# A change to a kernel

A Trainium2 kernel in raw Bass. Each change is traced through the code before it is run; then its result is given, and at the end why.

## The inputs

From the reference program:

~~~python
kernel_name = 'mk_adaln_d2_jaxref_r8_339e1a'
~~~

The reference program's inputs, by name, type and shape:

~~~text
L0_attn_x: float32 [2, 1024, 128]
L0_attn_W_in: float32 [512, 128]
L0_attn_conv_w: float32 [256, 4]
L0_attn_conv_b: float32 [256]
L0_attn_W_x: float32 [96, 256]
L0_attn_W_dt: float32 [256, 64]
L0_attn_b_dt: float32 [256]
L0_attn_A_log: float32 [256, 16]
L0_attn_D_param: float32 [256]
L0_attn_W_out: float32 [128, 256]
L0_ffn_router_w: float32 [8, 128]
L0_ffn_w1: float32 [8, 512, 128]
L0_ffn_b1: float32 [8, 512]
L0_ffn_w2: float32 [8, 128, 512]
L0_ffn_b2: float32 [8, 128]
L0_c: float32 [2, 128]
L0_wmod: float32 [128, 768]
L1_attn_rms_weight: float32 [128]
L1_attn_w_A: float32 [128, 128]
L1_attn_b_A: float32 [128]
L1_attn_w_x: float32 [128, 128]
L1_attn_w_sidegate: float32 [128, 128]
L1_attn_w_output: float32 [128, 128]
L1_attn_w_o: float32 [128, 128]
L1_ffn_router_w: float32 [16, 128]
L1_ffn_router_bias: float32 [16]
L1_ffn_bank_mag: float32 [16, 128, 256]
L1_ffn_bank_freq: float32 [16, 128, 256]
L1_ffn_bank_phase: float32 [16, 256]
L1_ffn_bank_down: float32 [16, 256, 128]
L1_ffn_norm_w: float32 [128]
L1_c: float32 [2, 128]
L1_wmod: float32 [128, 768]
~~~

## The kernel

This version passes the check below. Parts that the changes do not touch are left out, as marked.

~~~python
from contextlib import ExitStack
import concourse.bass as bass
from concourse import mybir
F32 = mybir.dt.float32
BF16 = mybir.dt.bfloat16
I32 = mybir.dt.int32
ALU = mybir.AluOpType
ACT = mybir.ActivationFunctionType
AX = mybir.AxisListType.X
P = 128
BATCH = 2
T = 2048
NTILE = T // P
CHUNK = 512
NCHUNK = T // CHUNK
CT = CHUNK // P
SEQ = T // BATCH
C = 128
DIN = 256
ND = DIN // P
NS = 16
TAPS = 4
PAD = TAPS - 1
R = 64
E0, F0 = 8, 512
# ... lines 26 to 36 stand in the diff
LN_EPS = 1e-5
RMS_EPS1 = 1e-5
RMS_EPS2 = 1e-6
# ... lines 40 to 46 left out
TP, C_BANK, Y_BANK = 0, 0, 6
DECAY = (1, 2, 5)
FRONT, BACK = 3, 4
# ... lines 50 to 55 left out
TAB = 96
BRING, CRING = 3, 3
def columns(widths):
    at, out = 0, {}
# ... lines 60 to 67 left out
def adaln_two_layers(nc, x, consts, vecs, w_in, conv_rows, w_x, w_dt, w_out, w1, b1, w2, b2, wmod,
                     w4, wo, mf, phase, down, norm_w, rbias1, out):
    h_dram = [nc.dram_tensor(f"h_dram{l}", (T + 1, C), F32, kind="Internal").ap() for l in range(2)]
# ... lines 71 to 76 left out
    with ctx:
        start_at = 16512
        top = [start_at]
        def place(name, shape, dt=F32, at=None):
            size = 2 if dt == BF16 else 4
            for s in shape[1:]:
                size *= s
            begin = top[0] if at is None else at
            end = begin + (size + 31) // 32 * 32
            if at is None:
                top[0] = end
            assert end <= 229344, (name, end)
            return nc.alloc_sbuf_tensor_at(name, shape, dt, offset=begin), end
        def put(name, shape, dt=F32):
            return place(name, shape, dt)[0]
        def sem(name):
            return ctx.enter_context(nc.semaphore(name))
# ... lines 94 to 100 left out
        mod = put("mod", [P, 2, BATCH, 6, C])
# ... lines 102 to 117 left out
        rows_i = put("rows_i", [P, 2, ST1], I32)
# ... lines 119 to 124 left out
        tile_i = put("tile_i", [P, 2, ST1], I32)
        sc_at = top[0]
        sc_wide = put("sc_wide", [P, 2 * BATCH, P])
        zero_s, e = place("zero_s", [P, C], at=sc_at)
        ones_c, e = place("ones_c", [P, P], at=e)
        diag_g, e = place("diag_g", [P, BATCH, P], at=e)
        modT = put("modT", [P, BATCH, 4])
        modT0 = put("modT0", [P, BATCH, 2])
# ... lines 133 to 149 stand in the diff
        gateT, e = place("gateT", [P, T], at=e)
        scanT, e = place("scanT", [P, T], at=e)
        sq1, e = place("sq1", [P, CHUNK], at=e)
        xnT, e = place("xnT", [P, NCHUNK, CHUNK], at=e)
        assert e <= m_at
        freq, e = place("freq", [P, ST1, H1], at=f0_at)
        assert e <= m_at
        y1 = [None, None]
        y1[0], e = place("y1a", [P, NTILE, C], at=f0_at)
# ... lines 159 to 161 left out
        assert e <= m_at
# ... lines 163 to 169 left out
        wmod_s, _ = place("wmod_s", [P, 2, 6 * C], at=e)
# ... lines 171 to 180 left out
        wout_s, _ = place("wout_s", [P, ND, C], at=e1)
        prod, e = place("prod", [P, RING, ND, CHUNK], at=e)
        carry, e = place("carry", [P, ND, NS], at=e)
        yT, _ = place("yT", [P, ND, CHUNK], at=route_at + E1 * NTILE * 4)
# ... lines 185 to 189 left out
        m_end = e
        mf_s, e = place("mf_s", [P, E1, 2 * H1], at=m_at)
        phase_s, e = place("phase_s", [P, E1, H1], at=e)
# ... lines 193 to 201 stand in the diff
        y0 = [None, None]
        y0[0], e = place("y0a", [P, NTILE, C], at=e)
        y0[1], e = place("y0b", [P, NTILE, C], at=e)
# ... lines 205 to 220 left out
        xl1, e = place("xl1", [P, XR, C], at=h_at)
# ... lines 222 to 229 left out
        ps = ctx.enter_context(nc.psum_tensor("ps", [P, 8, CHUNK], F32))
        def bank(b, n=1):
            return ps[:, b, :] if n == 1 else ps[:, b:b + n, :]
# ... lines 233 to 235 left out
        def decay_of(g, d):
            return bank(DECAY[(2 * g + d) % 3])
# ... lines 238 to 244 left out
        def dt_bank(d):
            return (FRONT, BACK)[d]
        def out_bank(c):
            return BACK if c + 1 < NCHUNK else FRONT
        def z_bank(c, d):
# ... lines 250 to 271 stand in the diff
            sp.dma_start(vec[:, :], vecs).then_inc(S["in_small"], 16)
            sp.dma_start(cst[:, :], consts).then_inc(S["in_small"], 16)
            for c in range(NCHUNK):
                sp.dma_start(x_tok[:, c * CT:(c + 1) * CT, :], x_rows[:, c * CT:(c + 1) * CT, :]).then_inc(S["in_x"], 16)
            sp.dma_start(wmod_s[:, :, :], wmod).then_inc(S["in_wmod"], 16)
            for dst, src in ((win_s[:, :], w_in), (convr_s[:, :, :], conv_rows.partition_broadcast(P)),
                             (wx_s[:, :, :], w_x), (wdt_s[:, :], w_dt), (wout_s[:, :, :], w_out)):
                sp.dma_start(dst, src).then_inc(S["in_ssm"], 16)
# ... lines 280 to 286 stand in the diff
            sp.sem_inc(S["xt_ps1"], 2)
            sp.sem_inc(S["dn_sb1"], 2)
            def save_rows(l, c):
                if l == 0:
                    sp.wait_ge(S["h_ready"], NCHUNK + c + 1)
                else:
                    sp.wait_ge(S["rows1"], c + 1)
                rows = h_dram[l][1 + c * CHUNK:1 + (c + 1) * CHUNK, :].rearrange("(t p) c -> p t c", p=P)
                sp.dma_start(rows, h_tok[:, c * CT:(c + 1) * CT, :]).then_inc(S[f"h_saved{l}"], 16)
            sp.wait_ge(S["zeros_set"], 1)
            for l in range(2):
                sp.dma_start(h_dram[l][0:1, :], zero_s[0:1, :]).then_inc(S[f"h_saved{l}"], 16)
            for c in range(NCHUNK):
                sp.wait_ge(S["bcf_ready"], c + 1)
                sp.dma_start(b_rows[c], bc_f[:, c % 2, :]).then_inc(S["b_rows_saved"], 16)
                sp.wait_ge(S["b_rows_saved"], 16 * (c + 1))
                for k in range(c * NS // 2, (c + 1) * NS // 2):
                    n = 2 * k - c * NS
                    if k >= BRING:
                        sp.wait_ge(S["bu_ready"], 2 * (k - BRING + 1))
                    sp.dma_start(b_sb[:, k % BRING, :, :], b_rows[c, n:n + 2, :].partition_broadcast(P)).then_inc(b_loaded[k % BRING], 16)
# ... lines 308 to 314 stand in the diff
            save_rows(0, NCHUNK - 2)
            save_rows(0, NCHUNK - 1)
# ... lines 317 to 333 stand in the diff
                save_rows(1, c)
            sp.wait_ge(S["up_sb1"], ST1 + GT)
            sp.dma_start(down_s[:, :, :, :], down).then_inc(S["in_down"], 16)
            for c in range(NCHUNK):
                load_rows(1, ST1, c, y1)
            for c in range(NCHUNK):
                sp.wait_ge(S["o_final"], c + 1)
                sp.dma_start(out_rows[:, c * CT:(c + 1) * CT, :], x_tok[:, c * CT:(c + 1) * CT, :]).then_inc(S["stored"], 16)
            sp.wait_ge(S["stored"], 16 * NCHUNK)
        @block.gpsimd
        def _(pool):
            chain = [0]
            def then(ins):
# ... lines 347 to 357 stand in the diff
                                        ys[:, j % XR, :], None).then_inc(saved[j % XR], 16)
            def weigh_tiles(l, st):
                for k in range(2):
                    ks = slice(k * NTILE, (k + 1) * NTILE)
                    pool.wait_ge(S["j_hot_ready"], 2 * l + k + 1)
                    nc.gpsimd.tensor_tensor(j_rows[:, k, 0:st, :], j_hot[:, k, 0:st, :],
                                            cst[:, K["jiota"]][:, ks].unsqueeze(1).broadcast_to([P, st, NTILE]),
# ... lines 365 to 375 left out
            pool.wait_ge(S["mod_ps"], 2 * BATCH)
            pool.memset(zero_s[0:1, :], 0.0).then_inc(S["zeros_set"], 1)
# ... lines 378 to 399 left out
            def router_rows(l, c, turned, count, done):
                h = h_tok[:, c * CT:(c + 1) * CT, :]
                wide = lambda k: mod[:, l, c // 2, k, :].unsqueeze(1).broadcast_to([P, CT, C])
                pool.wait_ge(S[turned], count)
                then(nc.gpsimd.tensor_tensor(h, h, wide(CB), ALU.mult))
                nc.gpsimd.tensor_tensor(h, h, wide(SB), ALU.add).then_inc(S[done], 1)
            for k in range(PAIRS):
                inputs(2 * k)
                inputs(2 * k + 1)
                if k:
                    products(2 * k - 1)
# ... lines 411 to 423 stand in the diff
                then(nc.gpsimd.tensor_scalar(ln_rs[:, c, :], ln_mv[:, c, :, 1], LN_EPS, None, ALU.add))
                then(nc.gpsimd.tensor_tensor(ln_rs[:, c, :], ln_rs[:, c, :], eps_s[:, 3:4].broadcast_to([P, CT]), ALU.pow))
# ... lines 426 to 432 stand in the diff
            weigh_first(1)
            inverse_std(0, "ln1", "rs1")
            weigh_first(2)
# ... lines 436 to 443 left out
            inverse_std(3, "ln2", "rs2")
            router_rows(1, 1, "t2_ps", 2, "rows1")
            router_rows(1, 2, "t2_ps", 3, "rows1")
# ... lines 447 to 453 stand in the diff
        def _(act):
            chain = [0]
            def then(ins):
                chain[0] += 1
                ins.then_inc(S["act_chain"], 1)
                act.wait_ge(S["act_chain"], chain[0])
            LOG_EXP, SILU_TANH_SIN, SIGMOID = "natural_log_exp_and_others", "silu_and_others", "sigmoid_and_others"
            def rstd(s, c):
                act.wait_ge(S["ln_stats"], s * NCHUNK + c + 1)
                if s == 0:
                    then(nc.scalar.activation(ln_rs[:, c, :], ln_m2[:, c, :], ACT.Ln, bias=vec_eps(LN_EPS), scale=1.0 / C))
# ... lines 465 to 469 left out
            act.wait_ge(S["in_small"], 32)
            act.wait_ge(S["consts_b"], 6)
            nc.scalar.activation(sc_wide[:, :, :], vec[:, V["c"]].unsqueeze(2).broadcast_to([P, 2 * BATCH, P]), ACT.Silu).then_inc(S["mod_silu"], 1)
# ... lines 473 to 476 left out
            def columns_first(c):
                act.wait_ge(S["hT_ps"], c + 1)
                act.wait_ge(S["pad_zeroed"], 1)
                nc.scalar.activation(chunk_of(hT, c), bank(TP), ACT.Copy).then_inc(S["hT_sb"], 1)
            def z_copy(c, d):
# ... lines 482 to 484 left out
                nc.scalar.activation(zsT[:, c % 2, d, :], bank(z_bank(c, d)), ACT.Copy).then_inc(S["z_raw"], 1)
            def conv_copy(c, d):
                act.wait_ge(S["conv_ps"], 2 * c + d + 1)
                nc.scalar.activation(xcT[:, c % 2, d, :], bank(conv_bank(c, d)), ACT.Identity,
                                     bias=conv_b[:, d:d + 1]).then_inc(S["xc_raw"], 1)
# ... lines 490 to 498 left out
            def low_and_rows(c):
# ... lines 500 to 503 left out
                nc.scalar.activation(dtlow[:, :], ps[0:R, b, :], ACT.Copy).then_inc(S["dtlow_sb"], 1)
                nc.scalar.activation(bc_f[:, c % 2, :], ps[R:R + 2 * NS, b, :], ACT.Copy).then_inc(S["bcf_ready"], 1)
# ... lines 506 to 531 left out
            def normed_rows(c):
                act.wait_ge(S["rs1"], c + 1)
                for t in range(CT):
                    ins = nc.scalar.activation(h_tok[:, c * CT + t, :], x_tok[:, c * CT + t, :], ACT.Identity,
                                               bias=ln_nmr[:, c, t:t + 1], scale=ln_rs[:, c, t:t + 1])
                ins.then_inc(S["xhat1"], 1)
            def columns_out(c):
# ... lines 539 to 542 left out
                nc.scalar.activation(hR[:, :], bank(BACK), ACT.Identity, bias=modT0[:, b, 1:2], scale=modT0[:, b, 0:1]).then_inc(S["hT_sb"], 1)
# ... lines 544 to 558 left out
            act.wait_ge(S["modT_ps"], 1)
# ... lines 560 to 583 left out
            nc.scalar.activation(route[:, 8, 0:E0 * NTILE], route[:, 8, 0:E0 * NTILE], ACT.Exp).then_inc(S["pick_exp_done"], 1)
            def weigh_rows(l, st):
                for k in range(2):
                    act.wait_ge(S["j_hot_ready"], 2 * l + k + 1)
# ... lines 588 to 611 stand in the diff
            nc.scalar.activation(phase_s[:, :, :], phase_s[:, :, :], ACT.Identity, bias=eps_s[:, 2:3], scale=1.0 / (2 * PI)).then_inc(S["phase_done"], 1)
            act.preload_act_table_set(LOG_EXP)
            def normed(c, rs_done, counted, done):
                act.wait_ge(S[rs_done], counted + c + 1)
                for t in range(CT):
                    ins = nc.scalar.activation(h_tok[:, c * CT + t, :], x_tok[:, c * CT + t, :], ACT.Identity,
                                               bias=ln_nmr[:, c, t:t + 1], scale=ln_rs[:, c, t:t + 1])
                ins.then_inc(S[done], 1)
            def columns_in(c):
                b = c // 2
                act.wait_ge(S["t1_ps"], c + 1)
                act.wait_ge(S["prep_done"], 1)
                nc.scalar.activation(chunk_of(hT, c), bank(XT1), ACT.Identity, bias=modT[:, b, 1:2], scale=modT[:, b, 0:1]).then_inc(S["hT1"], 1)
                if c:
                    act.wait_ge(S["ss_ps"], c)
                nc.scalar.activation(sq1[:, :], bank(XT1), ACT.Square, bias=modT[:, b, 1:2], scale=modT[:, b, 0:1]).then_inc(S["sq1"], 1)
# ... lines 628 to 631 left out
            def sigmoids(c):
                cs = slice(c * CHUNK, (c + 1) * CHUNK)
                act.wait_ge(S["p4_ps"], 4 * c + 2)
                nc.scalar.activation(sideT[:, cs], bank(PS), ACT.Sigmoid).then_inc(S["p4_side"], 1)
                act.wait_ge(S["p4_ps"], 4 * c + 3)
                nc.scalar.activation(aT[:, cs], bank(PA), ACT.Sigmoid, bias=vec[:, V["ba"]]).then_inc(S["p4_a"], 1)
                act.wait_ge(S["p4_ps"], 4 * c + 4)
                nc.scalar.activation(gateT[:, cs], bank(PG), ACT.Sigmoid).then_inc(S["p4_gate"], 1)
            def columns_router(c):
                b = c // 2
                act.wait_ge(S["t2_ps"], c + 1)
                nc.scalar.activation(chunk_of(hT, c), bank(XT2), ACT.Identity, bias=modT[:, b, 3:4], scale=modT[:, b, 2:3]).then_inc(S["hT2"], 1)
# ... lines 644 to 681 left out
            def freq_abs(p, u, q):
                act.wait_ge(S["freq_ps1"], p + 1)
                nc.scalar.activation(fabs[:, q, 2 * u:2 * u + 2, :].rearrange("p a h -> p (a h)"), bank(2 + 2 * u), ACT.Abs).then_inc(S["up_abs1"], 1)
            def mag_copy(p, u):
                act.wait_ge(S["mag_ps1"], p + 1)
                nc.scalar.activation(mag[:, bass.ds(p * 2, 2), :].rearrange("p a h -> p (a h)"), bank(3 + 2 * u), ACT.Copy).then_inc(S["mag_sb1"], 1)
# ... lines 688 to 690 left out
            def soft_log(g, q):
                act.wait_ge(S["soft_e1"], g + 1)
                nc.scalar.activation(fabs[:, q, :, :], fabs[:, q, :, :], ACT.Ln, bias=1.0).then_inc(S["soft_l1"], 1)
# ... lines 694 to 723 left out
            with act.Fori(0, NG - 1) as g:
# ... lines 725 to 727 left out
            def squares(c):
                act.wait_ge(S["o_mix"], c + 1)
                for t in range(c * CT, (c + 1) * CT):
                    ins = nc.scalar.activation(o1sq[:, t, :], o1[:, t, :], ACT.Square, scale=C ** -0.5, accum_out=ssum[:, t:t + 1])
                ins.then_inc(S["o_sq"], 1)
                ss = ssum[:, c * CT:(c + 1) * CT]
                act.wait_ge(S["o_sq"], c + 1)
# ... lines 735 to 741 stand in the diff
            act.preload_act_table_set(LOG_EXP)
            squares(0)
# ... lines 744 to 749 left out
        def _(pe):
# ... lines 751 to 777 left out
            pe.wait_ge(S["mod_silu"], 1)
            pe.wait_ge(S["in_wmod"], 16)
            pe.wait_ge(S["in_small"], 32)
            for lb, (q0, q1) in enumerate(((1, 2), (3, 4), (5, 6), (7, 0))):
                w = wmod_s[:, lb // BATCH, :]
                nc.tensor.matmul(bank(q0), sc_wide[:, lb, :], w[:, 0:CHUNK], start=True, stop=True)
                nc.tensor.matmul(ps[:, q1, 0:2 * C], sc_wide[:, lb, :], w[:, CHUNK:6 * C], start=True, stop=True).then_inc(S["mod_ps"], 1)
            pe.wait_ge(S["mod_done"], 1)
# ... lines 786 to 853 left out
            pe.wait_ge(S["in_ssm"], 80)
# ... lines 855 to 867 left out
            last.then_inc(S["modT_ps"], 1)
# ... lines 869 to 897 left out
            project_out(NCHUNK - 1)
            rows_back(NCHUNK - 1)
# ... lines 900 to 905 stand in the diff
            last.then_inc(S["modT_ps"], 1)
            def at(j):
# ... lines 908 to 973 stand in the diff
                if c:
                    pe.wait_ge(S["sq1"], c)
                for t in range(CT):
                    last = nc.tensor.transpose(ps[:, XT1, t * P:(t + 1) * P], h_tok[:, c * CT + t, :], ident)
                last.then_inc(S["t1_ps"], 1)
            def mean_square(c):
# ... lines 980 to 982 left out
                nc.tensor.matmul(bank(SQ1), ones_c[:, :], sq1[:, :], start=True, stop=True).then_inc(S["ss_ps"], 1)
            def project_in(c):
                pe.wait_ge(S["xn1"], c + 1)
                for m, b, free in ((1, PX, "b_gated"), (2, PS, "p4_side"), (0, PA, "p4_a"), (3, PG, "p4_gate")):
                    if c:
                        pe.wait_ge(S[free], c)
                    nc.tensor.matmul(bank(b), w4_s[:, m, :], xnT[:, c, :], start=True, stop=True).then_inc(S["p4_ps"], 1)
# ... lines 990 to 1040 left out
            ranks(1, E1)
            table(1, ST1)
            pe.wait_ge(S["tiles_ready"], 2)
# ... lines 1044 to 1050 stand in the diff
                pe.wait_ge(S["up_sb1"], p * 2 + 2)
                e = [expert_of(1, p * 2 + t, E1) for t in range(2)]
                for t in range(2):
                    last = nc.tensor.matmul(ps[:, 2 + 2 * u, t * H1:(t + 1) * H1], xt1[:, u, t * P:(t + 1) * P],
                                            mf_s[:, bass.ds(e[t], 1), H1:2 * H1].rearrange("p a f -> p (a f)"), start=True, stop=True)
                last.then_inc(S["freq_ps1"], 1)
                pe.wait_ge(S["mag_sb1"], p + 1)
                for t in range(2):
                    last = nc.tensor.matmul(ps[:, 3 + 2 * u, t * H1:(t + 1) * H1], xt1[:, u, t * P:(t + 1) * P],
                                            mf_s[:, bass.ds(e[t], 1), 0:H1].rearrange("p a f -> p (a f)"), start=True, stop=True)
# ... lines 1061 to 1088 left out
            pe.wait_ge(S["in_down"], 16)
# ... lines 1090 to 1098 left out
        def _(dve):
            chain = [0]
            def then(ins):
                chain[0] += 1
                ins.then_inc(S["dve_chain"], 1)
                dve.wait_ge(S["dve_chain"], chain[0])
            def norm_stats(c):
                for t in range(CT):
                    ins = nc.vector.bn_stats(stats[:, t, :], x_tok[:, c * CT + t, :])
# ... lines 1108 to 1114 left out
                ins = nc.vector.scalar_tensor_tensor(out=ln_m2[:, c, :], in0=ln_dif[:, c, :], scalar=C / 4.0, in1=ln_m2[:, c, :],
# ... lines 1116 to 1122 left out
            def norm_scale(c):
                dve.wait_ge(S["ln_rstd"], c + 1)
                for t in range(CT):
                    ins = nc.vector.tensor_scalar(h_tok[:, c * CT + t, :], x_tok[:, c * CT + t, :], ln_mean[:, c, t:t + 1],
# ... lines 1127 to 1136 left out
            def moments(c, done):
                for t in range(CT):
                    ins = nc.vector.bn_stats(stats[:, t, :], x_tok[:, c * CT + t, :])
                then(ins)
                for t in range(CT):
                    ins = nc.vector.bn_aggr(ln_mv[:, c, t, :], stats[:, t, :])
                ins.then_inc(S[done], 1)
            def take_logits(l, c, e, b):
                dve.wait_ge(S["logit_ps"], l * NCHUNK + c + 1)
                src = ps[:, b, 0:CT * E1].rearrange("p (t e) -> p t e", e=E1)[:, :, 0:e]
                dst = route[:, 0, 0:e * NTILE].rearrange("p (e t) -> p t e", t=NTILE)[:, c * CT:(c + 1) * CT, :]
                if l:
                    ins = nc.vector.tensor_tensor(dst, src, rb1_s[:, :].unsqueeze(1).broadcast_to([P, CT, e]), ALU.add)
                else:
                    ins = nc.vector.tensor_copy(dst, src)
                ins.then_inc(S["logit_sb"], 1)
                dve.wait_ge(S["logit_sb"], l * NCHUNK + c + 1)
            def best_two(e_n, ts):
# ... lines 1155 to 1162 left out
                for k in range(2):
                    src, best = (0, 3)[k], m12[:, k, ts]
# ... lines 1165 to 1229 left out
                nc.vector.tensor_copy(tile_i[TAB:TAB + 1, l, 0:st], tile_f[TAB:TAB + 1, 0:st]).then_inc(S["tiles_ready"], 1)
                dve.wait_ge(S["tiles_ready"], l + 1)
# ... lines 1232 to 1258 left out
            for lb, (q0, q1) in enumerate(((1, 2), (3, 4), (5, 6), (7, 0))):
# ... lines 1260 to 1262 left out
                ins = nc.vector.tensor_copy(m[:, CHUNK:6 * C], ps[:, q1, 0:2 * C])
# ... lines 1264 to 1317 left out
            def gate_y(c):
# ... lines 1319 to 1322 left out
                nc.vector.tensor_tensor(yT[:, :, :], bank(Y_BANK, 2), zsT[:, c % 2, :, :], ALU.mult).then_inc(S["y_ready"], 1)
            def add_x(c):
                dve.wait_ge(S["o_ps"], c + 1)
                xs = x_tok[:, c * CT:(c + 1) * CT, :]
                nc.vector.tensor_tensor(xs, xs, bank(out_bank(c)).rearrange("p (t c) -> p t c", c=C), ALU.add).then_inc(S["x_added"], 1)
# ... lines 1328 to 1350 left out
            take_logits(0, NCHUNK - 2, E0, BACK)
            scales(ST0)
            add_x(NCHUNK - 1)
            inverse_std(NCHUNK - 1)
            best_two(E0, slice(0, NTILE - CT))
            take_logits(0, NCHUNK - 1, E0, BACK)
            best_two(E0, slice(NTILE - CT, NTILE))
            pick(0, E0, ST0)
            dve.wait_ge(S["in_l1"], 32)
            then(nc.vector.tensor_scalar(w4_s[:, :, :], w4_s[:, :, :], vec[:, V["rmsw"]], None, ALU.mult))
            ga = mod[:, 1, :, GA, :]
            then(nc.vector.tensor_tensor(wo_g[:, :, :], ga, wo_s[:, :].unsqueeze(1).broadcast_to([P, BATCH, C]), ALU.mult))
# ... lines 1363 to 1405 stand in the diff
                else:
                    dve.wait_ge(S["y_scaled"], NCHUNK + c - 1)
                for t in range(c * CT, (c + 1) * CT):
                    ins = nc.vector.scalar_tensor_tensor(out=o[:, t, :], in0=y[1][:, t, :], scalar=wts[:, 1, t:t + 1],
                                                         in1=y[0][:, t, :], op0=ALU.mult, op1=ALU.add)
                return ins
            def experts_in(c):
# ... lines 1413 to 1415 left out
                then(nc.vector.tensor_tensor(y, y, mod[:, 0, c // 2, GB, :].unsqueeze(1).broadcast_to([P, CT, C]), ALU.mult))
# ... lines 1417 to 1421 left out
            def gated_scan(c):
                cs = slice(c * CHUNK, (c + 1) * CHUNK)
                dve.wait_ge(S["p4_side"], c + 1)
                nc.vector.tensor_tensor(bT[:, cs], bank(PX), sideT[:, cs], ALU.mult).then_inc(S["b_gated"], 1)
# ... lines 1426 to 1431 left out
            def attention_in(c):
                xs = x_tok[:, c * CT:(c + 1) * CT, :]
                dve.wait_ge(S["o1_ps"], c + 1)
                nc.vector.tensor_tensor(xs, xs, bank(BK1).rearrange("p (t c) -> p t c", c=C), ALU.add).then_inc(S["x1_added"], 1)
# ... lines 1436 to 1453 left out
            dve.wait_ge(S["in_nw"], 32)
# ... lines 1455 to 1505 left out
            def hidden(g, q):
                gs = bass.ds(g * GT, GT)
                dve.wait_ge(S["trig1"], g + 1)
                nc.vector.tensor_tensor(hd1[:, q, :, :], mag[:, gs, :], freq[:, gs, :], ALU.mult).then_inc(S["hid1"], 1)
            def copy_ht(p, u):
                dve.wait_ge(S["ht_ps1"], p + 1)
                nc.vector.tensor_copy(ht1[:, u, :], bank(4 + u)).then_inc(S["ht_sb1"], 1)
            def copy_y(p, h, stored):
# ... lines 1514 to 1520 stand in the diff
                    if h % 2 == 0 and not (last and h):
                        hidden(g + (h // 2 + 1), 1 - h // 2)
                    if not (last and h == XR // 2 - 1):
                        copy_ht(p + (h + 1), (h + 1) % 2)
                    copy_y(p + h, h, stored)
# ... lines 1526 to 1528 left out
            with dve.Fori(0, ST1 // XR - 2) as i:
                down_steps(i * (XR // 2) + XR // 2, i * 2 + 2, i + 1)
            down_steps((ST1 - XR) // 2, NG - 2, ST1 // XR - 1, last=True)
            nc.vector.tensor_tensor(mod[:, 1, :, GB, :], mod[:, 1, :, GB, :], nw_s[:, :].unsqueeze(1).broadcast_to([P, BATCH, C]),
                                    ALU.mult).then_inc(S["dve_chain"], 1)
            chain[0] += 1
            def result(c):
# ... lines 1536 to 1538 left out
                for t in range(c * CT, (c + 1) * CT):
                    ins = nc.vector.scalar_tensor_tensor(out=o1[:, t, :], in0=o1[:, t, :], scalar=ssum[:, t:t + 1],
# ... lines 1541 to 1549 left out
def kernel(**inputs):
# ... lines 1551 to 1594 left out
    ins, aps = {}, []
    for name, a in arrays.items():
        a = np.ascontiguousarray(a)
        ins[f"in_{name}"] = a
        aps.append(nc.dram_tensor(f"in_{name}", a.shape, _mybir.dt.from_np(a.dtype), kind="ExternalInput").ap())
# ... lines 1600 to 1603 left out
~~~

## The check

Each version is built for the chip and then run in the instruction-level simulator with its race detector on. The run must end, and the outputs must be finite and agree with the reference within bounds. A version can fail by a data race, a semaphore race, a deadlock, NaN or inf, wrong values, a read of memory that it has not written, or a refusal by the build. The simulator fills memory that was never written with NaN and refuses most reads of bytes that still belong to an earlier tile.

## Change 1, to the kernel above

~~~diff
--- before.py
+++ after.py
@@ -26,11 +26,11 @@
 E1, H1 = 16, 256
 FK0, FK1 = F0 // P, H1 // P
 ST0 = (2 * T + E0 * (P - 1)) // P
-ST0 += -ST0 % 4
 ST1 = (2 * T + E1 * (P - 1)) // P
 ST1 += -ST1 % 4
 XR = 8
-BATCHED = 1
+AHEAD0 = 13
+WR = 3
 PICKS = 2 * NTILE
 GT = 4
 NG = ST1 // GT
@@ -133,17 +133,20 @@
         ln_mv = put("ln_mv", [P, NCHUNK, CT, 2])
         ln_nmr = put("ln_nmr", [P, NCHUNK, CT])
         eps_s = put("eps_s", [P, 4])
+        neg_at = top[0]
         neg_a = put("neg_a", [P, ND, NS])
+        b1T, _ = place("b1T", [P, E0, FK0], at=neg_at)
         hR = put("hR", [P, CHUNK])
         nw_s = put("nw_s", [P, C])
         rb1_s = put("rb1_s", [P, E1])
         xcmp_at = top[0]
         xcmp = put("xcmp", [P, ST1 * E1])
         f0_at = top[0]
-        w1_s, e = place("w1_s", [P, E0, F0], at=f0_at)
-        w2_s, e = place("w2_s", [P, E0, FK0, C], at=e)
+        w1r, _ = place("w1r", [P, WR, F0], at=f0_at)
+        w2_s, e = place("w2_s", [P, E0, FK0, C], at=f0_at + E0 * F0 * 4)
         b2_s, s_at = place("b2_s", [P, E0, C], at=e)
-        b1_s, m_at = place("b1_s", [P, E0, F0], at=s_at)
+        b1_r, _ = place("b1_r", [E0, F0], at=s_at)
+        m_at = s_at + E0 * F0 * 4
         aT, e = place("aT", [P, T], at=f0_at)
         bT, e = place("bT", [P, T], at=e)
         sideT, e = place("sideT", [P, T], at=e)
@@ -193,9 +196,8 @@
         w_end = e
         down_s, e = place("down_s", [P, E1, FK1, C], at=w_end - E1 * H1 * 4)
         assert e <= w_end
-        xl0, e = place("xl0", [P, XR, C], at=w_end)
+        xl0, e = place("xl0", [P, 2 * XR, C], at=w_end)
         xt0, e = place("xt0", [P, 2, P], at=e)
-        hp0, e = place("hp0", [P, 2, F0], at=e)
         ht0, e = place("ht0", [P, 2, F0], at=e)
         ys0, e = place("ys0", [P, XR, C], at=e)
         y0_at = e
@@ -250,22 +252,24 @@
             return FRONT if c else (FRONT, BACK)[d]
         ident = cst[:, K["ident"]]
         conv_b, b_dt, d_skip = vec[:, V["convb"]], vec[:, V["bdt"]], vec[:, V["dskip"]]
-        names = ("in_small in_x in_wmod in_ssm in_w1 in_l1 in_nw in_phase in_down zeros_set h_saved0 h_saved1 mod_silu mod_ps mod_done "
+        names = ("in_small in_x in_wmod in_ssm in_w1 in_b1 in_l1 in_nw in_phase in_down zeros_set h_saved0 h_saved1 mod_silu mod_ps mod_done "
  "consts_b ln_stats ln_rstd h_ready hT_ps hT_sb conv_ps z_ps xc_ready zs_ready dbl_ps dtlow_sb "
  "dt_ps dt_taken softp_done dt_ready bcf_ready b_rows_saved z_raw xc_raw c_ps a_ready bu_ready scan_done prod_ready prod_pool "
  "sum_done y_ready o_ps x_added logit_ps logit_sb neg_ready pad_zeroed "
  "mask_ready rank_ps pick_exp pick_exp_done tiles_ready j_hot_ready p_hot_ready hi_ready lo_ready table_ps rows_ready "
- "xt_ps0 xt_sb0 up_ps0 up_sb0 ht_ps0 ht_sb0 dn_ps0 dn_sb0 "
+ "xt_ps0 xt_sb0 up_ps0 first_sb0 second_sb0 dn_ps0 dn_sb0 b1_ps b1_ready "
  "modT_ps prep_done y_scaled ln1 rs1 rms1 rs2 xhat1 t1_ps hT1 sq1 ss_ps xn1 o1_ps x1_added ln2 xhat2 t2_ps hT2 rows1 p4_ps p4_a p4_side p4_gate gated_y b_gated carried in_f1 "
  "xt_ps1 xt_sb1 freq_ps1 mag_ps1 up_abs1 mag_sb1 up_sb1 soft_e1 soft_l1 theta1 whole1 turned1 trig1 hid1 ht_ps1 ht_sb1 dn_ps1 dn_sb1 "
  "o_mix o_sq o_rstd o_final stored act_chain dve_chain pool_chain phase_done w_scaled").split()
         S = {n: sem(n) for n in names}
         loaded = [sem(f"rows_loaded{u}") for u in range(XR)]
-        gathered = {(l, c): sem(f"gathered{l}_{c}") for l in range(2) for c in range(NCHUNK)}
+        gathered = [sem(f"gathered{c}") for c in range(NCHUNK)]
         b_loaded = [sem(f"b_loaded{u}") for u in range(BRING)]
         c_loaded = [sem(f"c_loaded{u}") for u in range(CRING)]
         saved = [sem(f"rows_out{u}") for u in range(XR)]
-        ROUND = (0, ST0 // XR)
+        w1_loaded = [sem(f"w1_loaded{u}") for u in range(WR)]
+        def rounds(l, u):
+            return l * len(range(u, ST0, XR))
         block = ctx.enter_context(nc.Block())
         @block.sync
         def _(sp):
@@ -280,7 +284,7 @@
             later = []
             for e in range(E0):
                 es = slice(e, e + 1)
-                later += [(w1_s[:, es, :], w1[:, es, :], "in_w1"), (w2_s[:, es, :, :], w2[:, es, :, :], "in_w1")]
+                later += [(w2_s[:, es, :, :], w2[:, es, :, :], "in_w1")]
             later += [(b2_s[:, :, :], b2.partition_broadcast(P), "in_w1"), (nw_s[:, :], norm_w.partition_broadcast(P), "in_nw"),
                       (rb1_s[:, :], rbias1.partition_broadcast(P), "in_nw")]
             sp.sem_inc(S["xt_ps0"], 2)
@@ -308,7 +312,7 @@
                     if k >= CRING:
                         sp.wait_ge(S["prod_pool"], k - CRING + 1)
                     sp.dma_start(c_sb[:, k % CRING, :], b_rows[c, NS + n + 1, :].partition_broadcast(P)).then_inc(c_loaded[k % CRING], 16)
-                    for dst, src, done in later[2 * k - 8:2 * k - 6] if k >= 4 else ():
+                    for dst, src, done in later[k - 4:k - 3] if k >= 4 else ():
                         sp.dma_start(dst, src).then_inc(S[done], 16)
                     if n == 4 and c >= 2:
                         save_rows(0, c - 2)
@@ -317,17 +321,23 @@
             sp.wait_ge(S["x_added"], NCHUNK)
             sp.dma_start(w4_s[:, :, :], w4).then_inc(S["in_l1"], 16)
             sp.dma_start(wo_s[:, :], wo).then_inc(S["in_l1"], 16)
-            sp.dma_start(b1_s[:, :, :], b1.partition_broadcast(P)).then_inc(S["in_w1"], 16)
+            sp.dma_start(b1_r[:, :], b1).then_inc(S["in_b1"], 16)
             sp.dma_start(mf_s[:, :, :], mf).then_inc(S["in_f1"], 16)
             sp.dma_start(phase_s[:, :, :], phase.partition_broadcast(P)).then_inc(S["in_phase"], 16)
+            sp.wait_ge(S["tiles_ready"], 1)
+            for j in range(ST0):
+                e = sp.value_load(tile_i[TAB:TAB + 1, 0, j:j + 1], min_val=0, max_val=E0 - 1)
+                if j >= WR:
+                    sp.wait_ge(S["up_ps0"], j - WR + 1)
+                sp.dma_start(w1r[:, j % WR, :], w1[:, bass.ds(e, 1), :].rearrange("p a f -> p (a f)")).then_inc(w1_loaded[j % WR], 16)
             def load_rows(l, n, c, y):
                 if c == 0:
                     for u in range(XR):
-                        sp.wait_ge(saved[u], 16 * (ROUND[l] + n // XR))
+                        sp.wait_ge(saved[u], 16 * (rounds(l, u) + len(range(u, n, XR))))
                 for k in range(2):
                     at = k * T + c * CHUNK
                     rows = y_dram[l][at:at + CHUNK, :].rearrange("(t p) c -> p t c", p=P)
-                    sp.dma_start(y[k][:, c * CT:(c + 1) * CT, :], rows).then_inc(gathered[l, c], 16)
+                    sp.dma_start(y[k][:, c * CT:(c + 1) * CT, :], rows).then_inc(gathered[c], 16)
             for c in range(NCHUNK):
                 load_rows(0, ST0, c, y0)
             for c in range(NCHUNK):
@@ -347,11 +357,14 @@
                 chain[0] += 1
                 ins.then_inc(S["pool_chain"], 1)
                 pool.wait_ge(S["pool_chain"], chain[0])
-            def take_rows(l, j, xl):
-                if j >= XR:
-                    pool.wait_ge(S[f"xt_ps{l}"], j - XR + 3)
-                pool.indirect_dma_start(xl[:, j % XR, :], None, h_dram[l],
-                                        bass.IndirectOffsetOnAxis(ap=rows_i[:, 0, j:j + 1], axis=0)).then_inc(loaded[j % XR], 16)
+            def take_rows(l, j, xl, slots):
+                u = j % XR
+                if j >= slots:
+                    pool.wait_ge(S[f"xt_ps{l}"], j - slots + 3)
+                if slots > XR and j >= XR:
+                    pool.wait_ge(loaded[u], 16 * (rounds(l, u) + j // XR))
+                pool.indirect_dma_start(xl[:, j % slots, :], None, h_dram[l],
+                                        bass.IndirectOffsetOnAxis(ap=rows_i[:, 0, j:j + 1], axis=0)).then_inc(loaded[u], 16)
             def put_rows(l, j, ys, copied):
                 pool.wait_ge(S[f"dn_sb{l}"], copied + 3)
                 pool.indirect_dma_start(y_dram[l], bass.IndirectOffsetOnAxis(ap=rows_i[:, 1, j:j + 1], axis=0),
@@ -411,13 +424,12 @@
             products(STEPS - 1)
             router_rows(0, NCHUNK - 1, "hT_ps", 2 * NCHUNK, "h_ready")
             weigh_tiles(0, ST0)
-            for j in range(XR):
-                take_rows(0, j, xl0)
-            for b in range(0, ST0, BATCHED):
-                for j in range(b + XR, min(b + XR + BATCHED, ST0)):
-                    take_rows(0, j, xl0)
-                for j in range(b, b + BATCHED):
-                    put_rows(0, j, ys0, j)
+            for j in range(AHEAD0):
+                take_rows(0, j, xl0, 2 * XR)
+            for j in range(ST0):
+                put_rows(0, j, ys0, j)
+                if j + AHEAD0 < ST0:
+                    take_rows(0, j + AHEAD0, xl0, 2 * XR)
             def inverse_std(c, moments_done, done):
                 pool.wait_ge(S[moments_done], c + 1)
                 nc.gpsimd.tensor_scalar(ln_nmr[:, c, :], ln_mv[:, c, :, 0], -1.0, None, ALU.mult)
@@ -426,7 +438,7 @@
                 nc.gpsimd.tensor_tensor(ln_nmr[:, c, :], ln_nmr[:, c, :], ln_rs[:, c, :], ALU.mult).then_inc(S[done], 1)
             def weigh_first(c):
                 ts = slice(c * CT, (c + 1) * CT)
-                pool.wait_ge(gathered[0, c], 16 * 2)
+                pool.wait_ge(gathered[c], 16 * 2)
                 nc.gpsimd.tensor_tensor(y0[0][:, ts, :], y0[0][:, ts, :], wts[:, 0, ts].unsqueeze(2).broadcast_to([P, CT, C]),
                                         ALU.mult).then_inc(S["y_scaled"], 1)
             weigh_first(0)
@@ -447,7 +459,7 @@
             router_rows(1, 3, "t2_ps", 4, "rows1")
             weigh_tiles(1, ST1)
             for j in range(ST1):
-                take_rows(1, j, xl1)
+                take_rows(1, j, xl1, XR)
             for j in range(ST1):
                 put_rows(1, j, ys1, j // 2)
         @block.scalar
@@ -588,24 +600,26 @@
                     nc.scalar.activation(j_rows[:, k, st:2 * st, :], j_hot[:, k, 0:st, :], ACT.Copy,
                                          scale=p_next[:, 0:1]).then_inc(S["lo_ready"], 1)
             weigh_rows(0, ST0)
-            act.sem_inc(S["xt_sb0"], 2)
-            act.sem_inc(S["ht_sb0"], 2)
-            def copy_xt(j, u):
+            act.wait_ge(S["b1_ps"], 1)
+            nc.scalar.activation(b1T[:, :, :], ps[:, C_BANK, 0:FK0 * E0].rearrange("p (k e) -> p e k", e=E0), ACT.Copy).then_inc(S["b1_ready"], 1)
+            act.wait_ge(S["b1_ready"], 1)
+            def copy_xt0(j):
                 act.wait_ge(S["xt_ps0"], j + 3)
-                nc.scalar.activation(xt0[:, u, :], ps[:, u, 0:P], ACT.Copy).then_inc(S["xt_sb0"], 1)
-            def relu_ht(j, u):
-                act.wait_ge(S["ht_ps0"], j + 3)
-                nc.scalar.activation(ht0[:, u, :], bank(4 + u), ACT.Relu).then_inc(S["ht_sb0"], 1)
-            copy_xt(0, 0)
-            copy_xt(1, 1)
-            with act.Fori(0, (ST0 - 4) // 4) as i:
-                for k in range(4):
-                    copy_xt(i * 4 + (k + 2), k % 2)
-                    relu_ht(i * 4 + k, k % 2)
-            for j in range(ST0 - 4, ST0):
+                nc.scalar.activation(xt0[:, j % 2, :], ps[:, j % 2, 0:P], ACT.Copy).then_inc(S["xt_sb0"], 1)
+            def first_half(j):
+                e = act.value_load(tile_i[TAB:TAB + 1, 0, j:j + 1], min_val=0, max_val=E0 - 1)
+                act.wait_ge(S["up_ps0"], j + 1)
+                for k in range(FK0 // 2):
+                    ins = nc.scalar.activation(ht0[:, j % 2, k * P:(k + 1) * P], ps[:, 2 + j % 2, k * P:(k + 1) * P], ACT.Relu,
+                                               bias=b1T[:, bass.ds(e, 1), k])
+                ins.then_inc(S["first_sb0"], 1)
+            act.wait_ge(S["tiles_ready"], 1)
+            copy_xt0(0)
+            copy_xt0(1)
+            for j in range(ST0):
+                first_half(j)
                 if j + 2 < ST0:
-                    copy_xt(j + 2, j % 2)
-                relu_ht(j, j % 2)
+                    copy_xt0(j + 2)
             act.wait_ge(S["in_f1"], 16)
             act.wait_ge(S["in_phase"], 16)
             nc.scalar.activation(mf_s[:, :, H1:2 * H1], mf_s[:, :, H1:2 * H1], ACT.Copy, scale=1.0 / (2 * PI)).then_inc(S["phase_done"], 1)
@@ -735,7 +749,7 @@
                 then(nc.scalar.activation(ss, ss, ACT.Ln, bias=vec_eps(RMS_EPS2)))
                 nc.scalar.activation(ss, ss, ACT.Exp, scale=-0.5).then_inc(S["o_rstd"], 1)
             def weigh_second(c):
-                act.wait_ge(gathered[1, c], 16 * 2)
+                act.wait_ge(gathered[c], 16 * 4)
                 for t in range(c * CT, (c + 1) * CT):
                     ins = nc.scalar.activation(y1[0][:, t, :], y1[0][:, t, :], ACT.Copy, scale=wts[:, 0, t:t + 1])
                 ins.then_inc(S["y_scaled"], 1)
@@ -900,6 +914,10 @@
             score_first(NCHUNK - 1)
             ranks(0, E0)
             table(0, ST0)
+            pe.wait_ge(S["in_b1"], 16)
+            for k in range(FK0):
+                last = nc.tensor.transpose(ps[:, C_BANK, k * E0:(k + 1) * E0], b1_r[:, k * P:(k + 1) * P], ident[0:E0, 0:E0])
+            last.then_inc(S["b1_ps"], 1)
             for b in range(BATCH):
                 for i, k in enumerate((CA, SA, CB, SB)):
                     last = nc.tensor.matmul(ps[:, BACK, b * 4 + i:b * 4 + i + 1], mod[:, 1, b, k, :], ident[:, 0:1], start=True, stop=True)
@@ -908,66 +926,41 @@
                 return slice(j, j + 1) if isinstance(j, int) else bass.ds(j, 1)
             def expert_of(l, j, n):
                 return pe.value_load(tile_i[TAB:TAB + 1, l, at(j)], min_val=0, max_val=n - 1)
-            def turn_x(j, j2, u):
-                pe.wait_ge(loaded[u], j2 * 16 + 16)
-                nc.tensor.transpose(ps[:, u % 2, 0:P], xl0[:, u, :], ident).then_inc(S["xt_ps0"], 1)
-            def up0(j, u):
+            def turn_x(j):
+                pe.wait_ge(loaded[j % XR], 16 * (j // XR + 1))
+                nc.tensor.transpose(ps[:, j % 2, 0:P], xl0[:, j % (2 * XR), :], ident).then_inc(S["xt_ps0"], 1)
+            def up0(j):
+                pe.wait_ge(S["xt_sb0"], j + 1)
+                pe.wait_ge(w1_loaded[j % WR], 16 * (j // WR + 1))
+                if j >= 2:
+                    pe.wait_ge(S["first_sb0"], j - 1)
+                    pe.wait_ge(S["second_sb0"], j - 1)
+                for k in range(FK0):
+                    b, at = 2 + k // 2 * 2 + j % 2, k % 2 * P
+                    last = nc.tensor.matmul(ps[:, b, at:at + P], w1r[:, j % WR, k * P:(k + 1) * P], xt0[:, j % 2, :], start=True, stop=True)
+                last.then_inc(S["up_ps0"], 1)
+            def down0(j):
                 e = expert_of(0, j, E0)
-                pe.wait_ge(S["xt_sb0"], j + 3)
-                nc.tensor.matmul(bank(2 + u), xt0[:, u, :], w1_s[:, bass.ds(e, 1), :].rearrange("p a f -> p (a f)"),
-                                 start=True, stop=True).then_inc(S["up_ps0"], 1)
-            def turn_h0(j, u):
-                pe.wait_ge(S["up_sb0"], j + 3)
+                pe.wait_ge(S["first_sb0"], j + 1)
+                pe.wait_ge(S["second_sb0"], j + 1)
+                if j >= 2:
+                    pe.wait_ge(S["dn_sb0"], j + 1)
                 for k in range(FK0):
-                    last = nc.tensor.transpose(ps[:, 4 + u, k * P:(k + 1) * P], hp0[:, u, k * P:(k + 1) * P], ident)
-                last.then_inc(S["ht_ps0"], 1)
-            def down0(j, u):
-                e = expert_of(0, j, E0)
-                pe.wait_ge(S["ht_sb0"], j + 3)
-                pe.wait_ge(S["dn_sb0"], j + 1)
-                for k in range(FK0):
-                    last = nc.tensor.matmul(ps[:, 6 + u, 0:C], ht0[:, u, k * P:(k + 1) * P],
+                    last = nc.tensor.matmul(ps[:, 6 + j % 2, 0:C], ht0[:, j % 2, k * P:(k + 1) * P],
                                             w2_s[:, bass.ds(e, 1), k, :].rearrange("p a c -> p (a c)"), start=k == 0, stop=k == FK0 - 1)
                 last.then_inc(S["dn_ps0"], 1)
             pe.wait_ge(S["tiles_ready"], 1)
-            pe.wait_ge(S["in_w1"], 16 * (2 * E0 + 2))
-            pe.sem_inc(S["up_ps0"], 2)
-            pe.sem_inc(S["ht_ps0"], 2)
-            pe.sem_inc(S["dn_ps0"], 2)
-            turn_x(0, 0, 0)
-            turn_x(1, 0, 1)
-            up0(0, 0)
-            turn_x(2, 0, 2)
-            up0(1, 1)
-            turn_h0(0, 0)
-            for j in (2, 3):
-                turn_x(j + 1, 0, j + 1)
-                up0(j, j % 2)
-                turn_h0(j - 1, 1 - j % 2)
-                down0(j - 2, j % 2)
-            with pe.Fori(0, (ST0 - XR) // XR) as i:
-                for k in range(XR):
-                    j, u = i * XR + (k + 4), k % 2
-                    turn_x(j + 1, i + (k + 5) // XR, (k + 5) % XR)
-                    up0(j, u)
-                    turn_h0(j - 1, 1 - u)
-                    down0(j - 2, u)
-            for j in (ST0 - 4, ST0 - 3):
-                turn_x(j + 1, (j + 1) // XR, (j + 1) % XR)
-                up0(j, j % 2)
-                turn_h0(j - 1, 1 - j % 2)
-                down0(j - 2, j % 2)
-            n = ST0
-            turn_x(n - 1, (n - 1) // XR, (n - 1) % XR)
-            up0(n - 2, 0)
-            turn_h0(n - 3, 1)
-            down0(n - 4, 0)
-            up0(n - 1, 1)
-            turn_h0(n - 2, 0)
-            down0(n - 3, 1)
-            turn_h0(n - 1, 1)
-            down0(n - 2, 0)
-            down0(n - 1, 1)
+            pe.wait_ge(S["in_w1"], 16 * (E0 + 1))
+            pe.wait_ge(S["b1_ready"], 1)
+            turn_x(0)
+            turn_x(1)
+            for j in range(ST0):
+                up0(j)
+                if j + 2 < ST0:
+                    turn_x(j + 2)
+                if j:
+                    down0(j - 1)
+            down0(ST0 - 1)
             pe.wait_ge(S["prep_done"], 1)
             def rows_in(c):
                 pe.wait_ge(S["xhat1"], NCHUNK + c + 1)
@@ -1044,7 +1037,7 @@
             pe.wait_ge(S["phase_done"], 2)
             def turn_pair(i, j):
                 for t in (j, j + 1):
-                    pe.wait_ge(loaded[t % XR], i * 16 + 16 * (ROUND[1] + t // XR + 1))
+                    pe.wait_ge(loaded[t % XR], i * 16 + 16 * (rounds(1, t % XR) + t // XR + 1))
                     nc.tensor.transpose(ps[:, j // 2 % 2, t % 2 * P:(t % 2 + 1) * P], xl1[:, t % XR, :], ident).then_inc(S["xt_ps1"], 1)
             def up_pair(p, u):
                 pe.wait_ge(S["xt_sb1"], p + 1)
@@ -1363,43 +1356,37 @@
             then(nc.vector.tensor_tensor(diag_g[:, :, :], ga, ident.unsqueeze(1).broadcast_to([P, BATCH, P]), ALU.mult))
             dve.wait_ge(S["modT_ps"], 2)
             nc.vector.tensor_copy(modT[:, :, :], ps[:, BACK, 0:BATCH * 4].rearrange("p (b k) -> p b k", k=4)).then_inc(S["prep_done"], 1)
-            dve.wait_ge(S["in_w1"], 16 * (2 * E0 + 2))
-            dve.sem_inc(S["up_sb0"], 2)
+            dve.wait_ge(S["in_w1"], 16 * (E0 + 1))
+            dve.wait_ge(S["b1_ready"], 1)
             dve.sem_inc(S["dn_sb0"], 2)
             def at(j):
                 return slice(j, j + 1) if isinstance(j, int) else bass.ds(j, 1)
             def expert_of(l, j, n):
                 return dve.value_load(tile_i[TAB:TAB + 1, l, at(j)], min_val=0, max_val=n - 1)
-            def bias_up(j, u):
+            def second_half(j):
                 e = expert_of(0, j, E0)
-                dve.wait_ge(S["up_ps0"], j + 3)
-                nc.vector.tensor_tensor(hp0[:, u, :], bank(2 + u), b1_s[:, bass.ds(e, 1), :].rearrange("p a f -> p (a f)"),
-                                        ALU.add).then_inc(S["up_sb0"], 1)
-            def bias_down(j, j2, u):
+                dve.wait_ge(S["up_ps0"], j + 1)
+                for k in range(FK0 // 2, FK0):
+                    ins = nc.vector.tensor_scalar(ht0[:, j % 2, k * P:(k + 1) * P], ps[:, 4 + j % 2, k % 2 * P:(k % 2 + 1) * P],
+                                                  b1T[:, bass.ds(e, 1), k], 0.0, ALU.add, ALU.max)
+                ins.then_inc(S["second_sb0"], 1)
+            def bias_down(j):
                 e = expert_of(0, j, E0)
-                dve.wait_ge(S["dn_ps0"], j + 3)
-                if j2 is not None:
-                    dve.wait_ge(saved[u], j2 * 16)
-                nc.vector.tensor_tensor(ys0[:, u, :], ps[:, 6 + u % 2, 0:C], b2_s[:, bass.ds(e, 1), :].rearrange("p a c -> p (a c)"),
+                dve.wait_ge(S["dn_ps0"], j + 1)
+                if j >= XR:
+                    dve.wait_ge(saved[j % XR], 16 * (j // XR))
+                nc.vector.tensor_tensor(ys0[:, j % XR, :], ps[:, 6 + j % 2, 0:C], b2_s[:, bass.ds(e, 1), :].rearrange("p a c -> p (a c)"),
                                         ALU.add).then_inc(S["dn_sb0"], 1)
-            bias_up(0, 0)
-            bias_up(1, 1)
-            for u in range(XR):
-                bias_up(u + 2, u % 2)
-                bias_down(u, None, u)
-            with dve.Fori(0, (ST0 - 2 * XR) // XR) as i:
-                for k in range(XR):
-                    bias_up(i * XR + (k + XR + 2), k % 2)
-                    bias_down(i * XR + (k + XR), i + 1, k)
-            for u in range(XR):
-                if u + 2 < XR:
-                    bias_up(ST0 - XR + u + 2, u % 2)
-                bias_down(ST0 - XR + u, ST0 // XR - 1, u)
+            second_half(0)
+            for j in range(ST0):
+                if j + 1 < ST0:
+                    second_half(j + 1)
+                bias_down(j)
             def mix(c, l, y, o):
                 if l == 0:
                     dve.wait_ge(S["y_scaled"], c + 1)
                 elif c < 2:
-                    dve.wait_ge(gathered[1, c], 16 * 2)
+                    dve.wait_ge(gathered[c], 16 * 4)
                     for t in range(c * CT, (c + 1) * CT):
                         ins = nc.vector.tensor_scalar(y[0][:, t, :], y[0][:, t, :], wts[:, 0, t:t + 1], None, ALU.mult)
                     then(ins)
@@ -1514,7 +1501,7 @@
                 dve.wait_ge(S["dn_ps1"], p + 1)
                 if stored is not None:
                     for t in range(2):
-                        dve.wait_ge(saved[2 * h + t], stored * 16 + 16 * ROUND[1])
+                        dve.wait_ge(saved[2 * h + t], stored * 16 + 16 * rounds(1, 2 * h + t))
                 nc.vector.tensor_copy(ys1[:, 2 * h:2 * h + 2, :].rearrange("p t c -> p (t c)"), ps[:, 6 + h % 2, 0:2 * C]).then_inc(S["dn_sb1"], 1)
             def down_steps(p, g, stored, last=False):
                 for h in range(XR // 2):
~~~

### Trace

1. The hunks in order:
- Constants: `ST0` loses its rounding; `AHEAD0 = 13`, `WR = 3`.
- SBUF: `b1T` over `neg_a`, ring `w1r` for `w1_s`, `b1_r` on 8 partitions for `b1_s`; `xl0` doubles, `hp0` goes.
- Semaphores: `in_b1`, `b1_ps`, `b1_ready`, `first_sb0`, `second_sb0`, `w1_loaded` come; `up_sb0`, `ht_ps0`, `ht_sb0` go; `gathered` is shared by both layers; `rounds` replaces `ROUND`.
- SP: shorter `later`, `b1_r` load, 39 streamed w1 loads, new counts in `load_rows`.
- Pool: `take_rows` with 16 slots, 13 ahead.
- ACT: copies b1T from bank 0, then `copy_xt0` and `first_half` (banks 2, 3).
- PE: b1 transposes into bank 0; `up0` writes banks 2 to 5; `turn_h0` goes.
- DVE: `second_half` (banks 4, 5), `bias_down` (banks 6, 7), all unrolled.

2. Tile counts. ST0 = (4096 + 1016) // 128 = 39; ST1 = 47, rounded to 48. For layer 0, `rounds(1, u)` is 5 for u = 0..6 and 4 for u = 7 (7, 15, 23, 31). `saved[7]` ends layer 0 at 64 and layer 1 at 160, and `load_rows` waits for 16*(4+6) = 160. These agree. The insides of `table`, `scales` and `pick` with an odd st are left out.

3. Space. w1r takes 6144 bytes of the old 16384; `w2_s` still starts at f0_at + 16384, and `m_at` is unchanged. `neg_a` is 2*16*4 = 128 bytes and `b1T` is 8*4*4 = 128. xl0 grows by 4096 bytes and the removed hp0 was 4096, so ht0, ys0 and y0 keep their places. b1_r is filled after `x_added` 4, as b1_s was, inside its range.

4. `later` has 8 + 3 = 11 entries, one per k from 4, finished at k = 14 of 32. `in_w1` gets 9 increments of 16, matching `16 * (E0 + 1)`; `in_nw` still gets 32.

5. Pool. take 8 waits `loaded[0]` >= 16, take 16 waits `xt_ps0` >= 3, met by the initial 2 plus `turn_x(0)`; take 38 waits 25, which is turn_x(22), the previous user of slot 6. put 0 needs `dn_sb0` >= 3, that is bias_down(0), which needs down0(0) in PE trip 1, after turn_x(3). Tiles 0 to 12 are already issued, so no cycle forms. Each `loaded` semaphore has one gather in flight.

6. w1 ring. Load 3 waits `up_ps0` >= 1, so up0(0) has read slot 0. PE up0(3) waits `w1_loaded[0]` >= 32. Load 38 waits 36, meaning up0(35). The register for e is read after `tiles_ready` on SP. The counts hold.

7. b1T. Transpose of b1_r[8, 128] with an 8x8 identity gives [128, 8] at k*8; the rearrange gives b1[e, 128k + p] at [p, e, k]. PE waits `in_b1`, ACT waits `b1_ps`, and PE, before turn_x(0) rewrites bank 0, waits `b1_ready`. Whether `ranks` or `table` left a reader on bank 0 stands in lines not shown.

8. Hidden product. lhsT = w1r chunk, rhs = xt0 gives [F, tokens], the layout that `down0` wants. ht0 slot reuse: first_half(2) waits `up_ps0` >= 3, and up0(2) follows down0(0) on PE. The Trainium skill's TensorE page says that matmuls start and complete in program order, so down0(0) has read ht0 by then. The DVE half follows the same way. xt0 slot 0 is rewritten by copy_xt0(2) after first_half(0), which waited for up0(0).

9. Banks in steady state. up0(2) waits `first_sb0` >= 1 and `second_sb0` >= 1, covering tile 0's readers. down0(2) waits `dn_sb0` >= 3, which is bias_down(0). down0(38) waits 39, bias_down(36). ACT reads banks 2 and 3 and DVE reads 4 and 5, so those two stay apart.

10. First trips of up0. For j = 0 and 1 there is no wait on `first_sb0` or `second_sb0`. What was in those banks before? `b, at = 2 + k // 2 * 2 + j % 2, k % 2 * P` with j = 0, k = 2 gives bank 4, columns 0:128. `FRONT, BACK = 3, 4`, and PE has just written `ps[:, BACK, b * 4 + i:b * 4 + i + 1]`, bank 4 columns 0..7, for modT. The reader is DVE: `dve.wait_ge(S["modT_ps"], 2)` then `nc.vector.tensor_copy(modT[:, :, :], ps[:, BACK, 0:BATCH * 4]...)`, which increments `prep_done`.

11. Does anything hold up0(0) behind that copy? PE's waits before it are `tiles_ready`, `in_w1`, `b1_ready`, `loaded[0]` and `loaded[1]`, `xt_sb0` >= 1 and `w1_loaded[0]`. `tiles_ready` comes from inside `pick`, before the copy. `b1_ready` is ACT after `b1_ps`. `loaded[0]` needs the row table; anything `pick` gives for it also precedes the copy. `w1_loaded[0]` needs only `tiles_ready` on SP. PE's `pe.wait_ge(S["prep_done"], 1)` stands after the whole loop.

12. DVE still has, between `pick` and the copy, the wait for `in_l1` and the three multiplies on w4_s, wo_g and diag_g. In the old code the first write to bank 4 was `turn_h0(0)`, behind `up_sb0` >= 3. That came from bias_up(0), which DVE issued after the modT copy. The removed wait was the only printed ordering.

13. So a PE write and a DVE read of bank 4, same columns, are unordered. The PSUM page of the Trainium skill calls a TensorE write with a VectorE read on one bank and quadrant a collision; if PE is early, modT also holds wrong values. up0(1) uses bank 5 and does not touch modT.

14. Remaining places. `gathered[c]`: layer 0 waits 32, layer 1 waits 64 for all four; the second pair follows layer 1's puts, which Pool issues after its layer 0 waits. The register-offset [P,1] bias on ACT and DVE is one value per partition; the Trainium skill does not say that a register offset is barred.

15. Weighing: the rings and counts close. The open place is bank 4, with `prep_done` waited for too late on PE. The missing order does not depend on timing, so the race detector is expected to report it first, ahead of any wrong value. A refusal over registers or an unseen use of bank 0 is less likely.

Verdict before the run: it fails with a data race (chance of passing: 8 in 100).

### Result

The version failed with a data race.

~~~text
PsumBankConflict: PSUM bank conflict (core 0): PE WRITE(ps) and the earlier DVE READ(ps) both use PSUM bank 4, partitions 0-31, and nothing orders them: the earlier instruction is DVE instruction #396 and engine PE is only synchronized with DVE instructions through #382.
Prior Instruction I-8716 : DVE TensorCopy wait:S[modT_ps]>=2 out=[dt.float32@modT_81_set:[[8, 128], [1, 8]]] in=[dt.float32@ps_set+2048:[[4096, 128], [1, 8]]]  update:S[prep_done]++1
Current Instruction I-4557 :  PE Matmult out=[dt.float32@ps_set+2048:[[4096, 128], [1, 128]]] in=[dt.float32@xt0_136_set:[[256, 128], [1, 128]], dt.float32@w1r_92_set+256:[[1536, 128], [1, 128]]] start_tensor_calc=True stop_tensor_calc=True tile_size=(128, 128) tile_position=(0, 0) 
~~~

## Trying a fix

Step 13, built on steps 10 to 12, found it. The PE Matmult I-4557 at `ps_set+2048`, bank 4, is up0(0) with k = 2; DVE TensorCopy I-8716, instruction #396, is the modT copy raising `prep_done`, and PE is synchronized only through #382.

~~~diff
--- before.py
+++ after.py
@@ -953,4 +953,5 @@
             pe.wait_ge(S["in_w1"], 16 * (E0 + 1))
             pe.wait_ge(S["b1_ready"], 1)
+            pe.wait_ge(S["prep_done"], 1)
             turn_x(0)
             turn_x(1)
~~~

PE now waits for `prep_done` >= 1 before any up0, so the modT read of bank 4 precedes its overwrite. No cycle forms: that copy needs `modT_ps` 2, already issued by PE, and `in_l1`, which SP loads before its wait for `tiles_ready`. The later wait merely becomes redundant. The remaining risk is a hidden second fault, in unseen users of bank 0 or `neg_a`, or in tables with the odd ST0 of 39. A pass is likely. Chance of passing: 77 in 100.

The patched version passed the check.

The pass confirms that the wait on `prep_done` closes the race; the patched version was not run on a chip. It cures the fault and keeps the whole change. It gives up a possible overlap: `turn_x(0)`, `turn_x(1)` and the bank 2 half of `up0(0)` now also wait for DVE's copy and the three multiplies before it. A wait inside `up0` for `j == 0`, ahead of `k = 2`, would let those go ahead and hold back only the bank 4 writes and what PE issues after them; that version was not run.

## Why change 1 failed

The deciding rule is in the Trainium skill's PSUM page: TensorE and VectorE must not touch one bank and quadrant at once, so a semaphore path has to lead from the last reader to the next writer. Before the change that path was `up_sb0` >= 3, the initial 2 plus `bias_up(0)`, which DVE's in-order queue placed after the modT copy.

On a chip an overlap raises `PSUM_COLLISION` and the read returns wrong data; an earlier PE write would corrupt modT. Whether the timing overlaps is not run.

The trace in hindsight. The forecast of the trace was right. Steps 10 to 13 decided it, and they hold. Recounted: ST0 is 5112 // 128 = 39, `saved[7]` ends at 16 * (4 + 6) = 160, and `in_w1` gets 9 increments.

Steps 2 and 7 left open the insides of `table`, `scales` and `pick` with an odd count, and earlier readers of bank 0. Step 11 partly rested on where unseen `pick` raises `tiles_ready`; the message, which shows no order up to the copy, bears it out. The failing run stopped at bank 4, which PE writes after its bank 0 transposes, so no outputs were compared. The patched version keeps 39 tiles and the bank 0 transposes and passes the check, which answers both for the simulator.

To carry over. When a change removes a stage and gives its PSUM banks to an earlier instruction, find the last read or write of each bank by any other engine before the loop and check that the new first write, in the trips without a wait, still has a semaphore path from that access.
